# A change to a kernel

A Trainium2 kernel in Tile. Each change is traced through the code before it is run; then its result is given, and at the end why.

## The inputs

From the reference program:

~~~python
kernel_name = 'mk_prb_d1_jaxref_r4_87b623'
~~~

The reference program's inputs, by name, type and shape:

~~~text
L0_attn_x: float32 [16, 512, 256]
L0_attn_Wq: float32 [256, 256]
L0_attn_bq: float32 [256]
L0_attn_Wk: float32 [256, 256]
L0_attn_bk: float32 [256]
L0_attn_Wv: float32 [256, 256]
L0_attn_bv: float32 [256]
L0_attn_Wo: float32 [256, 256]
L0_attn_bo: float32 [256]
L0_ffn_gate_w: float32 [8, 256]
L0_ffn_beta: float32 [8]
L0_ffn_gate_proj_w: float32 [8, 256, 512]
L0_ffn_up_proj_w: float32 [8, 256, 512]
L0_ffn_down_proj_w: float32 [8, 512, 256]
L0_ffn_shared_gate_w: float32 [1, 256, 512]
L0_ffn_shared_up_w: float32 [1, 256, 512]
L0_ffn_shared_down_w: float32 [1, 512, 256]
~~~

## The kernel

This version passes the check below.

~~~python
from contextlib import ExitStack, nullcontext
import concourse.bass as bass
import concourse.tile as tile
from concourse import mybir
from concourse.bass import ts
from concourse.masks import make_identity
from concourse._compat import with_exitstack
FP = mybir.dt.float32
I32 = mybir.dt.int32
AF = mybir.ActivationFunctionType
ALU = mybir.AluOpType
AX = mybir.AxisListType
B, S, D = 16, 512, 256
NH, DK = 16, 16
DA = DK + 1
E, M = 8, 512
P = 128
NT = S // P
TT = B * NT
KC = D // P
MC = M // P
Q = 32
NU = S // Q
WIN = P + Q
QD = 4
NB = 2 * TT + E - 1
SCALE = 1.0 / DK**0.5
MASKED = -10000.0
FAR = -1.0e30
EVERY = 1.0e-9
EPS = 1.0e-5
LOW = -3.0e38
FAINT = -9000.0
TINY = 1.0e-30
@with_exitstack
def block_kernel(ctx: ExitStack, tc: tile.TileContext, a: dict, out: bass.AP):
    nc = tc.nc
    PSUM = bass.MemoryType.PSUM
    const = ctx.enter_context(tc.tile_pool(name="const", bufs=1))
    one = ctx.enter_context(tc.tile_pool(name="one", bufs=1))
    two = ctx.enter_context(tc.tile_pool(name="two", bufs=2))
    three = ctx.enter_context(tc.tile_pool(name="three", bufs=3))
    four = ctx.enter_context(tc.tile_pool(name="four", bufs=4))
    six = ctx.enter_context(tc.tile_pool(name="six", bufs=6))
    dram = ctx.enter_context(tc.tile_pool(name="dram", bufs=1, space=bass.MemoryType.DRAM))
    ps_a = ctx.enter_context(tc.tile_pool(name="ps_a", bufs=5, space=PSUM))
    ps_b = ctx.enter_context(tc.tile_pool(name="ps_b", bufs=2, space=PSUM))
    ps_c = ctx.enter_context(tc.tile_pool(name="ps_c", bufs=1, space=PSUM))
    def bank_a():
        return ps_a.tile([P, 512], FP, tag="a", name="a")
    def bank_b():
        return ps_b.tile([P, 512], FP, tag="b", name="b")
    def bank_c():
        return ps_c.tile([P, 512], FP, tag="c", name="c")
    xn_d = dram.tile([TT * P + P // 2, D], FP, tag="xn_d", name="xn_d")
    xT_d = dram.tile([B, P, KC, S], FP, tag="xT_d", name="xT_d")
    v_d = dram.tile([B, S, D], FP, tag="v_d", name="v_d")
    acc_d = dram.tile([TT * P, D], FP, tag="acc_d", name="acc_d")
    y_d = dram.tile([2 * TT * P + P, D], FP, tag="y_d", name="y_d")
    by_tile = lambda d, b: d[b * S : (b + 1) * S].rearrange("(t p) d -> p t d", p=P)
    PART = KC * M
    def part_tile(i, name):
        return two.tile([P, PART], FP, tag=f"part{i}", name=name)
    NG = 3
    def load_x(bs):
        got = {}
        for i, b in enumerate(bs):
            x_in = part_tile(i, "x_in").rearrange("p (t d) -> p t d", d=D)
            nc.sync.dma_start(out=x_in, in_=a["x"][b].rearrange("(t p) d -> p t d", p=P))
            got[b] = x_in
        return got
    def load(name, shape, src):
        t = const.tile(shape, FP, tag=name, name=name)
        nc.sync.dma_start(out=t, in_=src)
        return t
    x_first = part_tile(0, "x_in").rearrange("p (t d) -> p t d", d=D)
    for t in range(NT):
        nc.sync.dma_start(out=x_first[:, t], in_=a["x"][0, ts(t, P)])
    wq = load("wq", [P, KC, D], a["wq"].rearrange("(c p) n -> p c n", p=P))
    bq = load("bq", [P, 2], a["bq"])
    wk_by = part_tile(0, "wk_by").rearrange("p (k c s n) -> p k c s n", k=KC, c=2, s=2)
    nc.sync.dma_start(
        out=wk_by.rearrange("p k c s n -> p k (c s n)"),
        in_=a["wk"].rearrange("(k p) j n -> p k (j n)", p=P),
    )
    bk_by = load("bk_by", [P, 4], a["bk"])
    NV = NH * DA + E
    wv_by = part_tile(1, "wv_by")[:, : KC * NV].rearrange("p (c n) -> p c n", c=KC)
    nc.sync.dma_start(out=wv_by, in_=a["wv"].rearrange("(c p) n -> p c n", p=P))
    bv_by = part_tile(2, "bv_by")[:, : NH * DA]
    nc.sync.dma_start(out=bv_by, in_=a["bv"].partition_broadcast(P))
    def by_chunk(t, i):
        return t.rearrange("p (c n) -> p c n", c=KC if i < 2 else MC)
    wg, wu, wd = (
        by_chunk(const.tile([P, PART], FP, tag=f"shared{i}", name=f"shared{i}"), i)
        for i in range(3)
    )
    for t, name in ((wg, "sg"), (wu, "su"), (wd, "sd")):
        nc.sync.dma_start(out=t, in_=a[name][0].rearrange("(c p) m -> p c m", p=P))
    bo = load("bo", [P, D], a["bo"].partition_broadcast(P))
    wo = load("wo", [P, KC, D], a["wo"].rearrange("(c p) n -> p c n", p=P))
    beta = load("beta", [P, E], a["beta"].partition_broadcast(P))
    ident = const.tile([P, P], FP, tag="ident", name="ident")
    make_identity(nc, ident)
    ones = const.tile([P, P], FP, tag="ones", name="ones")
    nc.gpsimd.memset(ones, 1.0)
    masked = const.tile([P, 1], FP, tag="masked", name="masked")
    nc.gpsimd.memset(masked, MASKED)
    window = const.tile([P, WIN], FP, tag="window", name="window")
    nc.gpsimd.memset(window, 0.0)
    for g in range(QD):
        rows = window[ts(g, Q)]
        nc.gpsimd.affine_select(
            out=rows, in_=rows, compare_op=ALU.is_ge, fill=FAR,
            base=0, pattern=[[1, WIN]], channel_multiplier=-1,
        )
        nc.gpsimd.affine_select(
            out=rows, in_=rows, compare_op=ALU.is_ge, fill=FAR,
            base=P, pattern=[[-1, WIN]], channel_multiplier=1,
        )
    earlier = const.tile([P, P], FP, tag="earlier", name="earlier")
    nc.gpsimd.memset(earlier, 1.0)
    nc.gpsimd.affine_select(
        out=earlier, in_=earlier, compare_op=ALU.is_gt, fill=0.0,
        base=0, pattern=[[1, P]], channel_multiplier=-1,
    )
    def count(name, pattern, n, by=0, base=0):
        t = const.tile([P, n], FP, tag=name, name=name)
        nc.gpsimd.iota(
            t, pattern=pattern, base=base, channel_multiplier=by,
            allow_small_or_imprecise_dtypes=True,
        )
        return t
    lane = count("lane", [[1, P]], P)
    block_no = count("block_no", [[1, NB]], NB)
    result_no = count("result_no", [[1, 2], [2 * P, TT]], 2 * TT, by=2, base=1)
    result_no = result_no.rearrange("p (k t) -> p k t", k=2)
    unused_no = count("unused_no", [[1, 1]], 1, by=1, base=1 + 2 * TT * P)
    last_first = count("last_first", [[-1, E]], E, base=E)
    wv = const.tile([P, KC, D + E], FP, tag="wv", name="wv")
    bv = const.tile([P, D], FP, tag="bv", name="bv")
    def by_group(to, by):
        for c in range(2):
            nc.gpsimd.tensor_copy(
                to.rearrange("p (g c s d) -> p c s g d", c=2, s=2, d=DK)[:, c],
                by.rearrange("p (c s g e) -> p c s g e", c=2, s=2, e=DA)[:, c, :, :, :DK],
            )
    for kc in range(KC):
        by_group(wv[:, kc, :D], wv_by[:, kc, : NH * DA])
    nc.gpsimd.tensor_copy(wv[:, :, D:], wv_by[:, :, NH * DA :])
    by_group(bv, bv_by)
    wk = const.tile([P, KC, 2, P], FP, tag="wk", name="wk")
    nc.gpsimd.tensor_tensor(wk, wk_by[:, :, :, 0], wk_by[:, :, :, 1], ALU.add)
    bk = const.tile([P, 2], FP, tag="bk", name="bk")
    nc.gpsimd.tensor_tensor(bk, bk_by[:, 0::2], bk_by[:, 1::2], ALU.add)
    logits = const.tile([P, TT, E], FP, tag="logits", name="logits")
    def add_bias(t):
        nc.gpsimd.tensor_tensor(t, t, bo.unsqueeze(1).to_broadcast([P, NT, D]), ALU.add)
    def norm(xs, first=None):
        n = len(xs) * NT
        st = two.tile([P, NG * NT, 6], FP, tag="st", name="st")
        mv = two.tile([P, NG * NT, 2], FP, tag="mv", name="mv")
        for i, x_sb in enumerate(xs.values()):
            for t in range(NT):
                nc.vector.bn_stats(st[:, i * NT + t], x_sb[:, t])
                if t % 2:
                    yield
        for i in range(n):
            nc.vector.bn_aggr(mv[:, i], st[:, i])
        yield
        small = lambda name: two.tile([P, NG * NT], FP, tag=name, name=name)[:, :n]
        var, root, rstd, yy = small("var"), small("root"), small("rstd"), small("yy")
        nc.vector.tensor_scalar_add(var, mv[:, :n, 1], EPS)
        nc.scalar.activation(root, var, AF.Sqrt)
        yield
        nc.vector.reciprocal(rstd, root)
        nc.vector.tensor_mul(yy, rstd, rstd)
        nc.vector.tensor_mul(yy, yy, var)
        nc.vector.tensor_scalar(yy, yy, -0.5, 1.5, ALU.mult, ALU.add)
        nc.vector.tensor_mul(rstd, rstd, yy)
        yield
        for i, (b, x_sb) in enumerate(xs.items()):
            xn = two.tile([P, NT, D], FP, tag="xn", name="xn")
            for t in range(NT):
                j = i * NT + t
                nc.vector.tensor_scalar(
                    xn[:, t], x_sb[:, t], mv[:, j, 0:1], rstd[:, j : j + 1],
                    ALU.subtract, ALU.mult,
                )
                if t % 2:
                    yield
            nc.sync.dma_start(out=by_tile(xn_d, b), in_=xn)
            if not first:
                add_bias(x_sb)
            tag = "xT" if first else "hr"
            xT = two.tile([P, KC, S], FP, tag=tag, name="xT_new")
            for c in range(KC):
                tp = bank_a()
                for t in range(NT):
                    nc.tensor.transpose(tp[:, ts(t, P)], xn[:, t, ts(c, P)], ident)
                nc.scalar.copy(xT[:, c], tp)
            if first:
                first(xT)
            nc.sync.dma_start(out=xT_d[b], in_=xT)
            yield
            v = four.tile([P, NT, D], FP, tag="acc", name="v_new")
            for t in range(NT):
                pv = bank_b()
                for c in range(KC):
                    nc.tensor.matmul(
                        pv[:, : D + E], lhsT=xT[:, c, ts(t, P)], rhs=wv[:, c],
                        start=c == 0, stop=c == KC - 1,
                    )
                nc.vector.tensor_tensor(v[:, t], pv[:, :D], bv, ALU.add)
                nc.scalar.copy(logits[:, b * NT + t], pv[:, D : D + E])
                if t % 2:
                    yield
            nc.sync.dma_start(out=v_d[b].rearrange("(t p) n -> p t n", p=P), in_=v)
            if first:
                load_values(ws[b])
                first_xT[b] = xT
            lane_sums(v)
            yield
            if not first:
                sum_values(b)
                nc.sync.dma_start(out=by_tile(acc_d, b), in_=x_sb)
                begun.add(b)
            normed.add(b)
    vall = const.tile([P, B, KC], FP, tag="vall", name="vall")
    vsum = one.tile([P, D], FP, tag="vsum", name="vsum")
    def lane_sums(v):
        nc.gpsimd.tensor_tensor(vsum, v[:, 0], v[:, 1], ALU.add)
        for t in range(2, NT):
            nc.gpsimd.tensor_tensor(vsum, vsum, v[:, t], ALU.add)
    def sum_values(b):
        pall = bank_b()
        for c in range(KC):
            rows = one.tile([P, 2, QD, DK], FP, tag=f"vsum{c}", name="vsum_c")
            nc.gpsimd.tensor_copy(
                rows, vsum.rearrange("p (g c s d) -> p c s g d", c=2, s=2, d=DK)[:, c]
            )
            nc.tensor.matmul(
                pall[:, c : c + 1], lhsT=rows.rearrange("p s g d -> p (s g d)"),
                rhs=ones[:, 0:1], start=True, stop=True,
            )
        nc.scalar.mul(vall[:, b], pall[:, :KC], EVERY)
    normed, begun, first_xT = set(), set(), {}
    def norms():
        groups = [range(b, min(b + NG, B)) for b in range(1, B, NG)]
        ahead = load_x(groups[0])
        for i in range(len(groups)):
            xs = ahead
            if i + 1 < len(groups):
                ahead = load_x(groups[i + 1])
            yield from norm(xs)
    slots = const.tile([P, TT, 2], I32, tag="slots", name="slots")
    prob = const.tile([P, 2, TT], FP, tag="prob", name="prob")
    expert = const.tile([P, NB], I32, tag="expert", name="expert")
    source = const.tile([P, NB], I32, tag="source", name="source")
    target = const.tile([P, NB], I32, tag="target", name="target")
    no_token = one.tile([P // 2, D], FP, tag="no_token", name="no_token")
    nc.gpsimd.memset(no_token, 0.0)
    nc.sync.dma_start(out=xn_d[TT * P :], in_=no_token)
    def wide(t):
        return t.unsqueeze(2).to_broadcast([P, TT, E])
    def every(t):
        return t.unsqueeze(1).to_broadcast([P, TT, E])
    def route():
        n = TT * E
        area = part_tile(0, "r_a").rearrange("p (k t e) -> p k t e", k=2, e=E)
        hots = part_tile(1, "r_b").rearrange("p (k t e) -> p k t e", k=2, e=E)
        sums = part_tile(2, "r_c")
        flat, per = sums[:, :n], sums[:, n:]
        places = part_tile(0, "r_d")
        upto, place = places[:, :n], places[:, n:]
        done = part_tile(1, "r_e")[:, : NB * (E - 1)].rearrange("p (b e) -> p b e", e=E - 1)
        small = part_tile(2, "r_f")[:, :n].rearrange("p (a k t) -> p a k t", a=4, k=2)
        score, work = area[:, 0], area[:, 1]
        nc.vector.tensor_tensor(score, logits, every(beta), ALU.add)
        pick = []
        chosen = small[:, 0]
        best = one.tile([P, TT], FP, tag="r_best", name="r_best")
        for k in range(2):
            nc.vector.tensor_reduce(best, score, AX.X, ALU.max)
            nc.vector.tensor_tensor(work, score, wide(best), ALU.is_equal)
            yield
            nc.vector.tensor_tensor(work, work, every(last_first), ALU.mult)
            nc.vector.tensor_reduce(best, work, AX.X, ALU.max)
            hot = hots[:, k]
            nc.vector.tensor_tensor(hot, every(last_first), wide(best), ALU.is_equal)
            yield
            nc.vector.tensor_tensor(work, hot, logits, ALU.mult)
            nc.vector.tensor_reduce(chosen[:, k], work, AX.X, ALU.add)
            if k == 0:
                nc.vector.scalar_tensor_tensor(score, hot, LOW, score, ALU.mult, ALU.add)
            pick.append(hot)
            yield
        nc.scalar.activation(prob, chosen, AF.Exp, scale=-1.0)
        nc.vector.tensor_scalar_add(prob, prob, 1.0)
        nc.vector.reciprocal(prob, prob)
        both = flat.rearrange("p (t e) -> p t e", e=E)
        nc.vector.tensor_tensor(both, pick[0], pick[1], ALU.add)
        before, total = bank_a(), bank_a()
        nc.tensor.matmul(before, lhsT=earlier, rhs=flat, start=True, stop=True)
        nc.tensor.matmul(total, lhsT=ones, rhs=flat, start=True, stop=True)
        yield
        nc.vector.tensor_copy(
            per.rearrange("p (e t) -> p t e", e=E), total.rearrange("p (t e) -> p t e", e=E)
        )
        nc.vector.tensor_tensor_scan(
            upto, ones[:, 0:1].to_broadcast([P, E * TT]), per, 0.0, ALU.mult, ALU.add
        )
        by_expert = upto.rearrange("p (e t) -> p e t", e=E)
        ends = one.tile([P, 2, E], FP, tag="r_ends", name="r_ends")
        nc.vector.tensor_copy(ends[:, 0], by_expert[:, :, TT - 1])
        each = one.tile([P, E], FP, tag="r_each", name="r_each")
        nc.vector.tensor_copy(each, ends[:, 0])
        nc.vector.tensor_tensor(each[:, 1:], ends[:, 0, 1:], ends[:, 0, : E - 1], ALU.subtract)
        whole = one.tile([P, E], I32, tag="r_whole", name="r_whole")
        nc.vector.tensor_scalar_add(each, each, float(P - 1))
        nc.vector.tensor_copy(whole, each)
        nc.vector.tensor_scalar(
            whole, whole, 7, 7, ALU.logical_shift_right, ALU.logical_shift_left
        )
        nc.vector.tensor_copy(each, whole)
        nc.vector.tensor_tensor_scan(
            ends[:, 1], ones[:, 0:1].to_broadcast([P, E]), each, 0.0, ALU.mult, ALU.add
        )
        yield
        nc.vector.tensor_tensor(upto, upto, per, ALU.subtract)
        base = by_expert
        nc.vector.tensor_tensor(each[:, 1:], ends[:, 1, : E - 1], ends[:, 0, : E - 1], ALU.subtract)
        nc.vector.tensor_tensor(
            base[:, 1:], base[:, 1:],
            each[:, 1:].unsqueeze(2).to_broadcast([P, E - 1, TT]), ALU.add,
        )
        place = place.rearrange("p (t e) -> p t e", e=E)
        nc.vector.tensor_tensor(
            place, before.rearrange("p (t e) -> p t e", e=E),
            base.rearrange("p e t -> p t e"), ALU.add,
        )
        slot = small[:, 1]
        for k in range(2):
            yield
            nc.vector.tensor_tensor(work, pick[k], place, ALU.mult)
            nc.vector.tensor_reduce(slot[:, k], work, AX.X, ALU.add)
        yield
        nc.vector.tensor_copy(slots, slot.rearrange("p k t -> p t k"))
        part = one.tile([P, 2, TT, 2], I32, tag="r_part", name="r_part")
        nc.vector.tensor_single_scalar(part[:, 0], slots, 7, op=ALU.logical_shift_right)
        nc.vector.tensor_single_scalar(part[:, 1], slots, P - 1, op=ALU.bitwise_and)
        where = small[:, 2:].rearrange("p a k t -> p a (k t)").rearrange(
            "p a (t k) -> p a t k", k=2
        )
        nc.vector.tensor_copy(where, part)
        first = one.tile([P, NB], FP, tag="r_first", name="r_first")
        nc.vector.tensor_scalar_mul(first, block_no, float(P))
        nc.vector.tensor_tensor(
            done, ends[:, 1, : E - 1].unsqueeze(1).to_broadcast([P, NB, E - 1]),
            first.unsqueeze(2).to_broadcast([P, NB, E - 1]), ALU.is_le,
        )
        yield
        nc.vector.tensor_reduce(first, done, AX.X, ALU.add)
        nc.vector.tensor_copy(expert, first)
        yield
        found = bank_b()
        ready = []
        def add_ready():
            for t, k, hot_l, hot_b in ready:
                nc.tensor.matmul(
                    found[:, :NB], lhsT=hot_l, rhs=hot_b,
                    start=t == 0 and k == 0, stop=t == TT - 1 and k == 1,
                )
            ready.clear()
        for t in range(TT):
            pairs_of = []
            for k in range(2):
                hot_l = six.tile([P, P], FP, tag="hot_l", name="hot_l")
                nc.vector.tensor_scalar(
                    hot_l, lane, where[:, 1, t, k : k + 1], None, ALU.is_equal
                )
                hot_b = six.tile([P, NB], FP, tag="hot_b", name="hot_b")
                nc.vector.tensor_scalar(
                    hot_b, block_no, where[:, 0, t, k : k + 1], result_no[:, k, t : t + 1],
                    ALU.is_equal, ALU.mult,
                )
                pairs_of.append((t, k, hot_l, hot_b))
            add_ready()
            ready.extend(pairs_of)
            if t % 2:
                yield
        add_ready()
        unused = first
        nc.vector.tensor_scalar(
            unused, found[:, :NB], 0.0, unused_no, ALU.is_equal, ALU.mult
        )
        nc.vector.tensor_tensor(unused, unused, found[:, :NB], ALU.add)
        nc.vector.tensor_scalar_add(unused, unused, -1.0)
        nc.vector.tensor_copy(target, unused)
        nc.vector.tensor_single_scalar(source, target, 1, op=ALU.logical_shift_right)
    STEP_BLOCKS = (range(0, 5), range(5, 8), range(8, 11), range(11, 14), range(14, NU))
    STEPS = 2 * len(STEP_BLOCKS)
    SEEN = WIN // Q
    ORDER = [*range(0, NU, SEEN), *(k for k in range(NU) if k % SEEN)]
    HALF = QD * DK
    spreads = [const.tile([P, NU, QD, Q], FP, tag=f"spread{c}", name="spread") for c in range(2)]
    for t in spreads:
        nc.gpsimd.memset(t, 0.0)
    spread_v = [const.tile([P, NU, HALF], FP, tag=f"values{s}", name="spread_v") for s in range(2)]
    for t in spread_v:
        nc.gpsimd.memset(t, 0.0)
    def spread(w, c):
        for s in range(2):
            for g in range(QD):
                rows = slice(HALF * s + DK * g, HALF * s + DK * (g + 1))
                nc.sync.dma_start(
                    out=spreads[c][rows, :, g],
                    in_=w["qT"][rows, c].rearrange("p (u q) -> p u q", q=Q),
                )
    def spread_values(w, c):
        for s in range(2):
            for g in range(QD):
                nc.gpsimd.tensor_copy(
                    spread_v[s][ts(g, Q), :, ts(g, DK)], w["v"][ts(g, Q), :, 2 * c + s]
                )
    ws = {b: {"b": b} for b in range(B)}
    def project_queries(w, xT):
        qT = w["qT"] = one.tile([P, 2, S], FP, tag="qT", name="qT")
        for i in range(2):
            pp = bank_a()
            for c in range(KC):
                nc.tensor.matmul(
                    pp, lhsT=wq[:, c, ts(i, P)], rhs=xT[:, c], start=c == 0, stop=c == KC - 1
                )
            nc.vector.tensor_scalar_add(qT[:, i], pp, bq[:, i : i + 1])
    def project_keys(w, xT):
        kT = w["kT"] = two.tile([P, 2, S], FP, tag="kT", name="kT")
        for i in range(2):
            pp = bank_a()
            for c in range(KC):
                nc.tensor.matmul(
                    pp, lhsT=wk[:, c, i],
                    rhs=xT[:, c], start=c == 0, stop=c == KC - 1,
                )
            nc.scalar.activation(kT[:, i], pp, AF.Identity, bias=bk[:, i : i + 1])
    def load_values(w):
        w["v"] = one.tile([P, NU, 4, DK], FP, tag="v", name="v")
        for g in range(QD):
            nc.sync.dma_start(
                out=w["v"][ts(g, Q)],
                in_=v_d[w["b"]].rearrange("(u k) (g i d) -> k u g i d", k=Q, g=QD, i=4)[:, :, g],
            )
    maxima = const.tile([P, B, 4, NU], FP, tag="maxima", name="maxima")
    def weigh(w, group, u, ps, to):
        least = maxima[:, w["b"], group, u : u + 1]
        n = to.shape[1]
        nc.vector.tensor_tensor_reduce(
            out=to, in0=ps, in1=window[:, WIN - n :], scale=-SCALE,
            scalar=-MASKED, op0=ALU.add, op1=ALU.min, accum_out=least,
        )
        nc.scalar.activation(
            to, to, AF.Exp, bias=least, scale=-1.0,
            accum_out=w["den"][:, u, group % 2 : group % 2 + 1],
        )
    def keys_of(u):
        return max(0, Q * u - P), Q * (u + 1)
    def score(w, group, u, ps):
        c, s = group // 2, group % 2
        rows = slice(HALF * s, HALF * (s + 1))
        f, e = keys_of(u)
        nc.tensor.matmul(
            ps, lhsT=spreads[c][rows, u].rearrange("p g q -> p (g q)"),
            rhs=w["kT"][rows, c, f:e], start=True, stop=True,
        )
    def new_sums():
        return two.tile([P, NU, 2], FP, tag="den", name="den")
    def scores(w, c, r):
        ps = [bank_a() for s in range(2)]
        if r == 0:
            w["den"] = new_sums()
        pr = [four.tile([P, 512], FP, tag="probs", name="probs") for s in range(2)]
        spans, at = [], 0
        for u in STEP_BLOCKS[r]:
            f, e = keys_of(u)
            spans.append((u, slice(at, at + e - f)))
            at += e - f
        for u, span in spans:
            for s in range(2):
                score(w, 2 * c + s, u, ps[s][:, span])
        for s in range(2):
            for u, span in spans:
                weigh(w, 2 * c + s, u, ps[s][:, span], pr[s][:, span])
        return pr
    TURNED = WIN * (NU - 1) + Q
    def turn(r, pr, pT):
        def moved(t, at, pattern):
            return bass.AP(tensor=t.tensor, offset=t.offset + at, ap=[t.ap[0], *pattern])
        at = 0
        blocks = STEP_BLOCKS[r]
        if blocks[0] < SEEN - 1:
            for u in blocks:
                n = u + 1
                nc.vector.transpose(
                    moved(pT, Q * u, [[P, n], [1, Q]]), moved(pr, at, [[Q, n], [1, Q]])
                )
                at += Q * n
        else:
            n, first = len(blocks), blocks[0] - SEEN + 1
            nc.vector.transpose(
                moved(pT, Q * blocks[0] + P * first, [[WIN, n], [P, SEEN], [1, Q]]),
                moved(pr, 0, [[WIN, n], [Q, SEEN], [1, Q]]),
            )
    def values(av, turned, ks):
        for k in ks:
            n = Q * min(SEEN, NU - k)
            for s in range(2):
                nc.tensor.matmul(
                    av[HALF * s : HALF * (s + 1), Q * k : Q * k + n], lhsT=spread_v[s][:, k],
                    rhs=turned[s][:, WIN * k : WIN * k + n],
                    start=k == ORDER[0], stop=k == ORDER[-1],
                )
    def invert(den):
        by_rows = one.tile([P, NU, 2], FP, tag="by_rows", name="by_rows")
        for s in range(2):
            for g in range(QD):
                nc.vector.tensor_scalar_max(
                    by_rows[ts(2 * s + g // 2, Q), :, g % 2], den[ts(g, Q), :, s], TINY
                )
        nc.vector.reciprocal(by_rows, by_rows)
        share = four.tile([P, S], FP, tag="probs", name="share")
        nc.vector.transpose(
            share.rearrange("p (u n d) -> p u n d", u=NU, n=2),
            by_rows.unsqueeze(3).to_broadcast([P, NU, 2, DK]),
        )
        return share
    PARTS = 8
    def attention():
        n_chunks, n_steps = 2 * B, len(STEP_BLOCKS)
        turned = [
            const.tile([P, TURNED], FP, tag=f"turned{s}", name="turned") for s in range(2)
        ]
        probs, dens = {}, {}
        for i in range(n_chunks * n_steps + 2):
            j, r = divmod(i, n_steps)
            b, c = min(j // 2, B - 1), j % 2
            w = ws[b] if j < n_chunks else None
            ended = j - 1 if j else None
            if w:
                if r == 1 and c == 0:
                    spread(w, 1)
                probs[i] = scores(w, c, r)
                dens[j] = w["den"]
                if b + 1 < B:
                    behind, n = ws[b + 1], (c - 1) * n_steps + r
                    if n == -2:
                        behind["xT"] = load_turned(b + 1)
                    elif n == 0:
                        project_queries(behind, behind["xT"])
                    elif n == 1:
                        spread(behind, 0)
                        project_keys(behind, behind.pop("xT"))
                    elif n == 2:
                        load_values(behind)
            yield b
            if i - 1 in probs:
                for pr, pT in zip(probs.pop(i - 1), turned):
                    turn((i - 1) % n_steps, pr, pT)
            yield b
            if ended is not None and r == 0:
                av = bank_c()
                if c == 0:
                    ws[ended // 2]["acc"] = load_sums(ended // 2)
            if ended is not None and r == 1:
                w2 = ws[ended // 2]
                if ended % 2 == 0:
                    w2["ctxT"] = one.tile([P, KC, S], FP, tag="ctxT", name="ctxT")
                share = invert(dens.pop(ended))
                nc.vector.tensor_tensor(w2["ctxT"][:, ended % 2], av, share, ALU.mult)
            if w and r == 1:
                spread_values(w, c)
            yield b
            yield b
            if ended is not None and r == 1 and ended % 2:
                output(ended // 2, ws.pop(ended // 2))
            for part in range(4):
                if ended is not None and r == 0:
                    values(av, turned, ORDER[4 * part : 4 * part + 4])
                yield b
    def masked_too():
        unseen = part_tile(2, "unseen")[:, : 2 * S - Q]
        nc.gpsimd.memset(unseen, 0.0)
        for g in range(QD):
            rows = unseen[ts(g, Q)]
            nc.gpsimd.affine_select(
                out=rows, in_=rows, compare_op=ALU.is_ge, fill=1.0,
                base=S - Q, pattern=[[-1, 2 * S - Q]], channel_multiplier=1,
            )
            nc.gpsimd.affine_select(
                out=rows, in_=rows, compare_op=ALU.is_ge, fill=1.0,
                base=P - (S - Q), pattern=[[1, 2 * S - Q]], channel_multiplier=-1,
            )
        def add_block(av, s, u, row, ks):
            turned = four.tile([P, 512], FP, tag="probs", name="row_turned")
            nc.vector.transpose(turned, row)
            for k in ks:
                nc.tensor.matmul(
                    av[HALF * s : HALF * (s + 1), ts(u, Q)], lhsT=spread_v[s][:, k],
                    rhs=turned[:, ts(k, Q)],
                    start=u == 0 and k == ks[0], stop=u == NU - 1 and k == ks[-1],
                )
        for b in range(B):
            w = {"b": b}
            xT = load_turned(b)
            project_queries(w, xT)
            project_keys(w, xT)
            load_values(w)
            ctxT = one.tile([P, KC, S], FP, tag="ctxT", name="ctxT")
            for c in range(2):
                w["den"] = new_sums()
                both = part_tile(0, "both").rearrange("p (k n) -> p k n", k=2)
                av = bank_c()
                spread(w, c)
                spread_values(w, c)
                for s in range(2):
                    group = 2 * c + s
                    for u in range(NU):
                        f, e = keys_of(u)
                        ps = bank_a()
                        score(w, group, u, ps[:, : e - f])
                        row = four.tile([P, 512], FP, tag="probs", name="row")
                        nc.vector.memset(row, 0.0)
                        weigh(w, group, u, ps[:, : e - f], row[:, f:e])
                        add_block(av, s, u, row, range(f // Q, e // Q))
                seen = part_tile(1, "seen")[:, :S]
                nc.scalar.copy(seen, av)
                den = new_sums()
                nc.vector.tensor_copy(den, w["den"])
                nc.vector.tensor_tensor(both[:, 0], seen, invert(w["den"]), ALU.mult)
                av = bank_c()
                for s in range(2):
                    group = 2 * c + s
                    far = one.tile([P, NU], FP, tag="far", name="far")
                    nc.scalar.activation(far, maxima[:, b, group], AF.Exp, bias=masked)
                    for u in range(NU):
                        row = four.tile([P, 512], FP, tag="probs", name="row")
                        at = S - Q - Q * u
                        nc.vector.tensor_scalar_mul(row, unseen[:, at : at + S], far[:, u : u + 1])
                        more = one.tile([P, 1], FP, tag="more", name="more")
                        nc.vector.tensor_reduce(more, row, AX.X, ALU.add)
                        nc.vector.tensor_tensor(
                            den[:, u, s : s + 1], den[:, u, s : s + 1], more, ALU.add
                        )
                        add_block(av, s, u, row, range(NU))
                nc.vector.tensor_tensor(seen, av, seen, ALU.add)
                nc.vector.tensor_tensor(both[:, 1], seen, invert(den), ALU.mult)
                nc.vector.tensor_tensor(ctxT[:, c], both[:, 1], both[:, 0], ALU.subtract)
            acc = four.tile([P, NT, D], FP, tag="acc", name="acc")
            nc.sync.dma_start(out=acc, in_=by_tile(out_rows, b))
            add_context(acc, ctxT)
            nc.sync.dma_start(out=by_tile(out_rows, b), in_=acc)
    def gated(h, pg, pu):
        nc.scalar.activation(h, pg, AF.Tanh, scale=0.5)
        nc.vector.scalar_tensor_tensor(h, h, 1.0, pg, ALU.add, ALU.mult)
        nc.vector.scalar_tensor_tensor(h, h, 0.5, pu, ALU.mult, ALU.mult)
    def gate_up(xT):
        whole = one.tile([P, MC, S], FP, tag="h", name="h")
        h = [whole[:, m] for m in range(MC)]
        for m in range(MC):
            pg, pu = bank_a(), bank_a()
            for wt, ps in ((wg, pg), (wu, pu)):
                for c in range(KC):
                    nc.tensor.matmul(
                        ps, lhsT=wt[:, c, ts(m, P)], rhs=xT[:, c],
                        start=c == 0, stop=c == KC - 1,
                    )
                    if c < KC - 1 or wt is wg:
                        yield
            gated(h[m], pg, pu)
            yield
        return h
    def add_product(acc, t, parts):
        po = bank_b()
        for n, (l, r) in enumerate(parts):
            nc.tensor.matmul(
                po[:, :D], lhsT=l, rhs=r, start=n == 0, stop=n == len(parts) - 1
            )
        nc.vector.tensor_tensor(acc[:, t], po[:, :D], acc[:, t], ALU.add)
    def add_down(acc, h):
        for t0 in range(0, NT, 2):
            order = [(t, m) for m0 in (0, MC - 1) for t in (t0, t0 + 1)
                     for m in range(m0, max(MC - 1, m0 + 1))]
            po = {t0: bank_b(), t0 + 1: bank_b()}
            for n, (t, m) in enumerate(order):
                nc.tensor.matmul(
                    po[t][:, :D], lhsT=h[m][:, ts(t, P)], rhs=wd[:, m],
                    start=m == 0, stop=m == MC - 1,
                )
                if m == MC - 1:
                    nc.vector.tensor_tensor(acc[:, t], po[t][:, :D], acc[:, t], ALU.add)
                if n % 2:
                    yield
    def load_turned(b):
        xT = two.tile([P, KC, S], FP, tag="xT", name="xT")
        nc.sync.dma_start(out=xT, in_=xT_d[b])
        return xT
    parts_of = {b: set() for b in range(B)}
    in_work = set()
    def load_sums(b):
        assert b not in in_work
        in_work.add(b)
        acc = four.tile([P, NT, D], FP, tag="acc", name="acc")
        if b in begun:
            nc.sync.dma_start(out=acc, in_=by_tile(acc_d, b))
        else:
            nc.sync.dma_start(out=acc, in_=by_tile(a["x"].rearrange("b s d -> (b s) d"), b))
            add_bias(acc)
            begun.add(b)
        return acc
    out_rows = out.rearrange("b s d -> (b s) d")
    def store_sums(b, acc, part):
        in_work.remove(b)
        parts_of[b].add(part)
        to = out_rows if len(parts_of[b]) == 3 else acc_d
        nc.sync.dma_start(out=by_tile(to, b), in_=acc)
    def free(b, slots):
        added = PARTS * (b + 1) * STEPS
        return b not in in_work | set(ahead) and (
            "attention" in parts_of[b] or clock[0] + slots < added
        )
    ahead = {}
    def early(b, behind):
        xT = first_xT.pop(b, None) or ahead.pop(b, None) or load_turned(b)
        acc = load_sums(b)
        h = yield from gate_up(xT)
        follow(behind)
        yield from add_down(acc, h)
        store_sums(b, acc, "shared")
    def follow(behind):
        b = behind()
        if b is not None:
            ahead[b] = load_turned(b)
    def add_context(acc, ctxT):
        for t in range(NT):
            add_product(acc, t, [(ctxT[:, c, ts(t, P)], wo[:, c]) for c in range(KC)])
    def output(b, w):
        ctxT, acc = w["ctxT"], w["acc"]
        for c in range(KC):
            nc.scalar.activation(
                ctxT[:, c], ctxT[:, c], AF.Identity, bias=vall[:, b, c : c + 1]
            )
        add_context(acc, ctxT)
        store_sums(b, acc, "attention")
    def experts():
        gathered, turned, weights, hidden, made, sums = {}, {}, {}, {}, {}, {}
        issued = [None]
        def fetch_weights(i, which):
            with tc.issue_after(issued[0].ins) if issued[0] else nullcontext():
                e = nc.sync.value_load(expert[0:1, i : i + 1], min_val=0, max_val=E - 1)
                for j in which:
                    t = by_chunk(part_tile(j, "w"), j)
                    issued[0] = nc.sync.dma_start(
                        out=t,
                        in_=a[("gp", "up", "dp")[j]][bass.ds(e, 1)].rearrange(
                            "o (c p) m -> p (o c) m", p=P
                        ),
                    )
                    weights[i, j] = t
        def gather(i):
            g = three.tile([P, D], FP, tag="xg", name="xg")
            nc.gpsimd.indirect_dma_start(
                out=g, out_offset=None, in_=xn_d,
                in_offset=bass.IndirectOffsetOnAxis(ap=source[:, i : i + 1], axis=0),
            )
            gathered[i] = g
        def turn(i):
            g = gathered.pop(i)
            tp = bank_b()
            for c in range(KC):
                nc.tensor.transpose(tp[:, ts(c, P)], g[:, ts(c, P)], ident)
            gT = two.tile([P, KC, P], FP, tag="xgT", name="xgT")
            nc.scalar.copy(gT.rearrange("p c q -> p (c q)"), tp[:, : KC * P])
            turned[i] = gT
        def half_hidden(i, which, half):
            if i not in hidden:
                hidden[i] = bank_a(), bank_a()
            for m in range(half * MC // 2, (half + 1) * MC // 2):
                for c in range(KC):
                    nc.tensor.matmul(
                        hidden[i][which][:, ts(m, P)],
                        lhsT=weights[i, which][:, c, ts(m, P)], rhs=turned[i][:, c],
                        start=c == 0, stop=c == KC - 1,
                    )
        def gate(i):
            turned.pop(i)
            del weights[i, 0], weights[i, 1]
            h = two.tile([P, KC, S], FP, tag="hr", name="hr")[:, 0]
            gated(h, *hidden.pop(i))
            made[i] = h
        def half_down(i, half):
            if half == 0:
                sums[i] = bank_b()
            po = sums[i]
            for m in range(half * MC // 2, (half + 1) * MC // 2):
                nc.tensor.matmul(
                    po[:, :D], lhsT=made[i][:, ts(m, P)], rhs=weights[i, 2][:, m],
                    start=m == 0, stop=m == MC - 1,
                )
            if half == 1:
                y = three.tile([P, D], FP, tag="y", name="y")
                nc.scalar.copy(y, sums.pop(i)[:, :D])
                nc.gpsimd.indirect_dma_start(
                    out=y_d, out_offset=bass.IndirectOffsetOnAxis(
                        ap=target[:, i : i + 1], axis=0
                    ),
                    in_=y, in_offset=None,
                )
                del made[i], weights[i, 2]
        fetch_weights(0, range(3))
        for i in range(2):
            gather(i)
        turn(0)
        for i in range(NB + 1):
            if i + 2 < NB:
                gather(i + 2)
            if i + 1 < NB:
                fetch_weights(i + 1, range(2))
            if i < NB:
                half_hidden(i, 0, 0)
                yield
                half_hidden(i, 0, 1)
                yield
                half_hidden(i, 1, 0)
                yield
                half_hidden(i, 1, 1)
                gate(i)
                yield
            if i + 1 < NB:
                turn(i + 1)
            if i >= 1:
                half_down(i - 1, 0)
                yield
                half_down(i - 1, 1)
                yield
            if i + 1 < NB:
                fetch_weights(i + 1, [2])
    def endings():
        added = []
        def add():
            b, half, acc, y = added.pop()
            tiles = slice(NT // 2 * half, NT // 2 * (half + 1))
            weight = prob[:, :, b * NT : (b + 1) * NT][:, :, tiles].rearrange("p k t -> p t k")
            nc.gpsimd.tensor_tensor(
                y, y, weight.unsqueeze(3).to_broadcast([P, NT // 2, 2, D]), ALU.mult
            )
            for k in range(2):
                nc.gpsimd.tensor_tensor(acc[:, tiles], acc[:, tiles], y[:, :, k], ALU.add)
            if half:
                store_sums(b, acc, "routed")
        left = set(range(B))
        while left or added:
            ready = [b for b in left if free(b, 20)] if all_routed else []
            if not ready:
                if added:
                    add()
                yield
                continue
            b = min(ready, key=lambda b: ("attention" in parts_of[b], b))
            left.remove(b)
            acc = load_sums(b)
            for half in range(2):
                y = two.tile([P, NT // 2, 2, D], FP, tag="xn", name="y_in")
                r0 = 2 * P * (b * NT + NT // 2 * half)
                nc.sync.dma_start(
                    out=y.rearrange("p t k d -> p t (k d)"),
                    in_=y_d[r0 : r0 + P * NT].rearrange("(t p k) d -> p t (k d)", p=P, k=2),
                )
                yield
                yield
                if added:
                    add()
                added.append((b, half, acc, y))
                yield
                if half == 0:
                    yield
    def background():
        yield from norms()
        yield from route()
    def filling():
        rest = list(range(B))
        def behind():
            if not routed:
                ready = [b for b in rest[:1] if b in normed]
            else:
                ready = [b for b in rest if free(b, 50)]
            return max(ready, key=lambda b: (b > now[0], b)) if routed and ready else (
                ready[0] if ready else None
            )
        while not routed:
            while rest[0] not in normed:
                yield None
            yield from early(rest.pop(0), behind)
        ahead.clear()
        for n, _ in enumerate(experts()):
            if n == NB * 6 - 8:
                follow(behind)
            yield None
        all_routed.append(True)
        while rest:
            b = next(iter(ahead), None)
            if b is None:
                b = behind()
            if b is None:
                yield None
                continue
            rest.remove(b)
            yield from early(b, behind)
    all_routed, now, clock = [], [0], [0]
    def test_maxima():
        top = one.tile([P, 1], FP, tag="top", name="top")
        nc.vector.tensor_reduce(top, maxima.rearrange("p b i u -> p (b i u)"), AX.X, ALU.max)
        row = bank_b()
        nc.tensor.transpose(row[:1, :P], top, ident)
        nc.vector.tensor_reduce(top[:1], row[:1, :P], AX.X, ALU.max)
        nc.vector.tensor_single_scalar(top[:1], top[:1], -FAINT, op=ALU.is_ge)
        again = one.tile([1, 1], I32, tag="again", name="again")
        nc.vector.tensor_copy(again, top[:1])
        return again
    def first_projections(xT):
        project_queries(ws[0], xT)
        spread(ws[0], 0)
        project_keys(ws[0], xT)
    for _ in norm({0: x_first}, first_projections):
        pass
    routed = []
    behind, fill, ends = background(), filling(), endings()
    slots_in_all = PARTS * (B * STEPS + 2)
    pace, owed = (NB * 6 + B * 24) / (slots_in_all - 4), 0.0
    for n, now[0] in enumerate(attention()):
        clock[0] = n
        if not routed and n % 8 in (0, 2, 4, 6, 7):
            if next(behind, routed) is routed:
                routed.append(True)
        owed += pace
        while owed >= 1:
            owed -= 1
            next(fill, None)
        next(ends, None)
        if n == 8:
            sum_values(0)
        if n == PARTS * (B * STEPS + 1):
            again = test_maxima()
    for _ in fill:
        pass
    for _ in ends:
        pass
    with tc.If(nc.values_load(again, min_val=0, max_val=1) > 0):
        masked_too()
def _laid_out(i):
    import numpy as np
    f = np.float32
    heads = lambda w: np.asarray(w).T.reshape(D, NH, DK)
    wk = np.zeros((D, 2, 2, 4, 2, DK), f)
    bk = np.zeros((2, 2, 4, 2, DK), f)
    k_w = heads(i["L0_attn_Wk"]).reshape(D, 2, 4, 2, DK)
    k_b = np.asarray(i["L0_attn_bk"]).reshape(2, 4, 2, DK)
    for s in range(2):
        wk[:, :, s, :, s] = k_w[:, :, :, s]
        bk[:, s, :, s] = k_b[:, :, s]
    wv = np.zeros((D, NH, DA), f)
    wv[:, :, :DK] = heads(i["L0_attn_Wv"])
    bv = np.ones((NH, DA), f)
    bv[:, :DK] = np.asarray(i["L0_attn_bv"]).reshape(NH, DK)
    return {
        "x": i["L0_attn_x"],
        "wq": np.asarray(i["L0_attn_Wq"]).T,
        "bq": np.asarray(i["L0_attn_bq"]).reshape(2, P).T,
        "wk": wk.reshape(D, 4, P),
        "bk": bk.reshape(4, P).T,
        "wv": np.concatenate(
            [wv.reshape(D, NH * DA), np.asarray(i["L0_ffn_gate_w"]).T], axis=1
        ),
        "bv": bv.reshape(NH * DA),
        "wo": np.asarray(i["L0_attn_Wo"]).T,
        "bo": i["L0_attn_bo"],
        "beta": i["L0_ffn_beta"],
        "gp": i["L0_ffn_gate_proj_w"],
        "up": i["L0_ffn_up_proj_w"],
        "dp": i["L0_ffn_down_proj_w"],
        "sg": i["L0_ffn_shared_gate_w"],
        "su": i["L0_ffn_shared_up_w"],
        "sd": i["L0_ffn_shared_down_w"],
    }
def kernel(**inputs):
    import numpy as np
    import concourse.bacc as bacc
    from concourse.bass_utils import run_bass_kernel_spmd
    nc = bacc.Bacc("TRN2", target_bir_lowering=False, num_devices=1)
    arrays, args = {}, {}
    for name, value in _laid_out(inputs).items():
        v = np.ascontiguousarray(value)
        arrays[f"in_{name}"] = v
        args[name] = nc.dram_tensor(
            f"in_{name}", v.shape, mybir.dt.from_np(v.dtype), kind="ExternalInput"
        ).ap()
    out = nc.dram_tensor("out_0", (B, S, D), FP, kind="ExternalOutput").ap()
    with tile.TileContext(nc) as tc:
        block_kernel(tc, args, out)
    r = run_bass_kernel_spmd(nc, [arrays], core_ids=[0])
    return r.results[0]["out_0"]
~~~

## The check

Each version is built for the chip and then run in the instruction-level simulator with its race detector on. The run must end, and the outputs must be finite and agree with the reference within bounds. A version can fail by a data race, a semaphore race, a deadlock, NaN or inf, wrong values, a read of memory that it has not written, or a refusal by the build. The simulator fills memory that was never written with NaN and refuses most reads of bytes that still belong to an earlier tile. Tile gives a tile its slot at its first write; tiles of one tag take their slots in the order in which the code first writes them, while other ready work may be reordered; a deadlock over slots is found when the kernel is built.

## Change 1, to the kernel above

~~~diff
--- before.py
+++ after.py
@@ -545,6 +545,9 @@
             b, c = min(j // 2, B - 1), j % 2
             w = ws[b] if j < n_chunks else None
             ended = j - 1 if j else None
+            if ended is not None and r == 1:
+                av = bank_c()
+                values(av, turned, ORDER)
             if w:
                 if r == 1 and c == 0:
                     spread(w, 1)
@@ -566,10 +569,8 @@
                 for pr, pT in zip(probs.pop(i - 1), turned):
                     turn((i - 1) % n_steps, pr, pT)
             yield b
-            if ended is not None and r == 0:
-                av = bank_c()
-                if c == 0:
-                    ws[ended // 2]["acc"] = load_sums(ended // 2)
+            if ended is not None and r == 0 and c == 0:
+                ws[ended // 2]["acc"] = load_sums(ended // 2)
             if ended is not None and r == 1:
                 w2 = ws[ended // 2]
                 if ended % 2 == 0:
@@ -582,9 +583,7 @@
             yield b
             if ended is not None and r == 1 and ended % 2:
                 output(ended // 2, ws.pop(ended // 2))
-            for part in range(4):
-                if ended is not None and r == 0:
-                    values(av, turned, ORDER[4 * part : 4 * part + 4])
+            for _ in range(PARTS - 4):
                 yield b
     def masked_too():
         unseen = part_tile(2, "unseen")[:, : 2 * S - Q]
@@ -848,12 +847,23 @@
         def add():
             b, half, acc, y = added.pop()
             tiles = slice(NT // 2 * half, NT // 2 * (half + 1))
-            weight = prob[:, :, b * NT : (b + 1) * NT][:, :, tiles].rearrange("p k t -> p t k")
-            nc.gpsimd.tensor_tensor(
-                y, y, weight.unsqueeze(3).to_broadcast([P, NT // 2, 2, D]), ALU.mult
-            )
-            for k in range(2):
-                nc.gpsimd.tensor_tensor(acc[:, tiles], acc[:, tiles], y[:, :, k], ALU.add)
+            weight = prob[:, :, b * NT : (b + 1) * NT][:, :, tiles]
+            if half:
+                for t in range(NT // 2):
+                    for k in range(2):
+                        nc.vector.scalar_tensor_tensor(
+                            acc[:, NT // 2 + t], y[:, t, k], weight[:, k, t : t + 1],
+                            acc[:, NT // 2 + t], ALU.mult, ALU.add,
+                        )
+            else:
+                nc.gpsimd.tensor_tensor(
+                    y, y,
+                    weight.rearrange("p k t -> p t k").unsqueeze(3).to_broadcast(
+                        [P, NT // 2, 2, D]
+                    ), ALU.mult,
+                )
+                for k in range(2):
+                    nc.gpsimd.tensor_tensor(acc[:, tiles], acc[:, tiles], y[:, :, k], ALU.add)
             if half:
                 store_sums(b, acc, "routed")
         left = set(range(B))
@@ -864,7 +874,9 @@
                     add()
                 yield
                 continue
-            b = min(ready, key=lambda b: ("attention" in parts_of[b], b))
+            b = min(
+                ready, key=lambda b: ("shared" in parts_of[b], "attention" in parts_of[b], b)
+            )
             left.remove(b)
             acc = load_sums(b)
             for half in range(2):
~~~

### Trace

1. The diff, hunk by hunk.
 - `attention`, top of a trip: at `r == 1` it takes `bank_c()` (tag "c", one bank) and issues all of `values(av, turned, ORDER)`. This reads `turned` and `spread_v`.
 - After the second yield: the old `av = bank_c()` at `r == 0` is removed. `load_sums` keeps its place under `r == 0 and c == 0`.
 - End of a trip: the four-part `values` loop becomes `for _ in range(PARTS - 4): yield b`.
 - `endings.add`: for `half == 1` the Pool multiply and adds become four VectorE `scalar_tensor_tensor` on `acc`, `y` and `prob`. Half 0 is unchanged in arithmetic.
 - `endings` pick: the key gains `"shared" in parts_of[b]` first. This alters which batch holds `in_work` and the "acc" and "xn" slots, and when.

2. Does the later `values` read `turned` after it is overwritten? Chunk 0 is scored at i=0..4, and `turn` of i-1 runs after the first yield of trip i.
 - Chunk 0's last turn (r=4) is therefore at i=5. Chunk 1's first turn is at i=6, after that trip's first yield.
 - `values` for chunk 0 now stands at the top of i=6, between the two.
 - Middle trip: chunk 15's last turn is at i=80, `values` at i=81, and the overwrite comes later in i=81.
 - Last: the range ends at 162, so i=160 has j=32, r=0 (turn of i=159). At i=161, r=1, `ended`=31 and `values` runs there with w None.
 - Tile orders the transposes after those reads, so the data is the right chunk's.

3. Is `spread_v` still the earlier chunk's? `spread_values(w, c)` for chunk j runs in trip 5j+1, after two yields, and `values` of chunk j-1 is at the top of that same trip. The contents written in trip 5(j-1)+1 are still there. For c=1 the source `w["v"]` is replaced by `load_values(behind)` only at n=2, c=1, r=2, which is after the use.

4. `av`: it is now written and read in one trip, by `tensor_tensor(w2["ctxT"][:, ended % 2], av, share, ...)`.
 - One bank is enough, as the previous `av` was read five trips earlier.
 - Start flags: k=0 starts, per s, on partitions 0–63 and 64–127. The Trainium skill's PSUM page says the start clears the bits of the bank on the quadrants written, so the two halves do not clear each other. Columns beyond k=0's 160 find clear bits and overwrite on first touch.
 - ORDER visits 0, 5, 10, 15 and then the rest, and stops on its last entry, as when it was split in four.
 - PE waits for DVE turns issued earlier, and the DVE multiply comes after. Every wait points back in code order, which leaves slots as the only source of a cycle.

5. Yield counts: four before and `PARTS - 4` = 4 after, so a trip still has 8. `free` and the clock test at `n == PARTS * (B * STEPS + 1)` keep their meaning.

6. New VectorE operands: `weight` is `prob[:, :, 4b:4b+4][:, :, 2:4]`, shape [P,2,2].
 - `weight[:, k, t:t+1]` is [P,1] fp32. `y[:, t, k]` is [P,256]. `acc[:, 2 + t]` is [P,256] for t=0,1, that is tiles 2 and 3.
 - All are SBUF, all start at partition 0, and the output equals in1 exactly. The vector page's hang needs two SBUF inputs in different quadrants, which is absent.
 - Result: acc + y·w for k=0 and then k=1, the same sum as before apart from rounding. The two halves touch disjoint columns of `acc`, and the store follows both.

7. Can the new key make an `assert b not in in_work` fire, or leave `for _ in fill` spinning on a batch that `ends` holds? The schedule has to be run.
 - NB=135, slots=1296, pace = 1194/1292 = 0.92415.
 - Background: 5·27 + 45 = 180 yields, 5 in 8 slots, so `routed` is set at n=288.
 - Fill: an `early` gives 16+8=24 yields. The 265th next falls at n=286, before `routed`, so batch 11 starts too. Batches 0–11 are then shared, with `rest`=[12,13,14,15].
 - Experts give 810 yields, nexts 289–1098. Their `follow` at next 1091 (n=1180) sees 12, 13 and 15 free. 14 fails 1230 < 1200, and 15 passes against 1280. With now=14 it chooses 15.

8. From n=1189, `all_routed` is set and early(15) loads 15, with `rest`=[12,13,14].
 - `ends` picks 12 (not shared) at 1189 and 13 at 1196. 12 is stored at 1198 and 13 at 1205, as a batch's second half is added two slots after the next pick, seven slots on.
 - Attention holds 14 from 1202 to 1212, so picks at 1203 and 1210 are 0 and 1.
 - At 1206 `follow` takes 13, already stored. early(15) stores at 1215 and early(13) loads then.
 - `ends` picks 14 at 1217 (stored 1226) and 15 at 1224 (1244 < 1280, stored 1233). Attention loads 15 only at 1282.
 - `follow` at 1232 takes 14, and early(14) loads at 1241. `follow` at 1258 takes 12, and early(12) loads at 1267 and ends at next 1195, n=1293.
 - `rest` is empty inside the main loop, so the spin has nothing to wait on. Remaining picks 2–11 run from 1231 to 1294, and `for _ in ends` completes the last. No batch is held twice.

9. Slots: "acc" has four. The most live together is one `early`, one attention and two in `ends` (one new, one with half 1 pending), which makes four. Norm's `v_new` on that tag ended before n=288. "xn" has two, and at most two `y` are live at a third's allocation because `add` precedes it. No load needs a fifth slot whose release lies later in the code.

10. Storing: `store_sums` writes `out_rows` only for the third part, in whatever order. 12 gets attention, routed, shared; 15 gets shared, routed, attention. Intermediate sums go through `acc_d`, and Tile orders load after store. `masked_too` comes after all.

11. Forecast: nothing found fails. The riskiest new access is the delayed read of `turned` and `spread_v`, closed by `values(av, turned, ORDER)` standing ahead of both the trip's `turn` and its `spread_values`. The new pick order closes by the slot run of step 8. A pass is expected.

Verdict before the run: it passes the check (chance of passing: 91 in 100).

### Result

The version passed the check.

## Why change 1 passed

A near version read memory that it had not written, or went out of bounds:

~~~text
RuntimeError: Attempt to read data for sbuf tensor maxima_198 (id: 46) accessed memory that's partially uninitialized
~~~

From that version to this one:

~~~diff
--- before.py
+++ after.py
@@ -582,10 +582,8 @@
             yield b
             yield b
-            yield b
             if ended is not None and r == 1 and ended % 2:
                 output(ended // 2, ws.pop(ended // 2))
-            for _ in range(PARTS - 5):
+            for _ in range(PARTS - 4):
                 yield b
-            yield b
     def masked_too():
         unseen = part_tile(2, "unseen")[:, : 2 * S - Q]
~~~

The easiest break is the trip length, not the moved `values`. The driver starts the read of all of `maxima` by slot number: `if n == PARTS * (B * STEPS + 1)`, that is 8 × 161 = 1288. This is safe only if a trip of `attention` has `PARTS` = 8 yields. The change replaces the four-part loop, which held four of them, by `for _ in range(PARTS - 4): yield b`; with the four yields before it the trip still has 8. Slot 1288 is then the first yield of trip 161, and the last `weigh` was issued in trip 159.

The near version had 2 + 3 + 3 + 1 = 9 yields. Slot 1288 is then the second yield of trip 143: chunk 28, batch 14, c = 0, r = 3. Groups 2 and 3 of batch 14, its blocks 14 and 15 of groups 0 and 1, and all of batch 15 were unwritten. The message names `maxima`, "partially uninitialized"; the reader is likely the `tensor_reduce` in `test_maxima`. The deciding rule is Tile's: it orders accesses as the code issues them, so a read issued before its writes finds nothing there.

The moved `values` also holds: it stands before the same trip's `turn` and `spread_values`.

The trace in hindsight. The forecast was right. Step 5 decided it: "four before and `PARTS - 4` = 4 after, so a trip still has 8", with the test at `n == PARTS * (B * STEPS + 1)` named. It did not say that this test starts the read of all of `maxima`, and the last step ranked `turned` as the riskiest access instead. Recounted: 27 and 45 background yields, routing at n=288, next 1091 at n=1180, picks at 1189 and 1196, attention's load of 15 at 1282, last pick at 1294. The pass settles, for the simulator, the doubts about the pick order, the slots and the moved `values`; a chip run was not run.

To carry over. When a change moves or replaces yields in a generator whose driver starts a read at a fixed slot number, recount the yields per trip and check that every write of the tile read is issued before that slot.
